# A change to a kernel

A Trainium2 kernel in raw Bass. Each change is traced through the code before it is run; then its result is given, and at the end why.

## The inputs

From the reference program:

~~~python
kernel_name = 'mk_macaron_d2_jaxref_r8_6f1f97'
~~~

The reference program's inputs, by name, type and shape:

~~~text
L0_attn_x: float32 [2, 512, 256]
L0_attn_w_qkv: float32 [256, 768]
L0_attn_w_out: float32 [256, 256]
L0_attn_ln_scale: float32 [16]
L0_attn_ln_bias: float32 [16]
L0_ffn_weight: float32 [256, 256]
L0_ffn_lora_A: float32 [8, 16, 256]
L0_ffn_lora_B: float32 [8, 256, 16]
L0_ffn_router_w: float32 [8, 256]
L1_attn_Wq: float32 [256, 256]
L1_attn_Wk: float32 [256, 256]
L1_attn_Wv: float32 [256, 256]
L1_attn_Wo: float32 [256, 256]
L1_attn_lambda_q1: float32 [8]
L1_attn_lambda_k1: float32 [8]
L1_attn_lambda_q2: float32 [8]
L1_attn_lambda_k2: float32 [8]
L1_attn_subln_weight: float32 [16]
L1_ffn_gate_w: float32 [32, 256]
L1_ffn_w1: float32 [32, 256, 176]
L1_ffn_w2: float32 [32, 176, 256]
L1_ffn_w3: float32 [32, 256, 176]
L1_ffn_sw1: float32 [256, 352]
L1_ffn_sw2: float32 [352, 256]
L1_ffn_sw3: float32 [256, 352]
~~~

## The kernel

This version passes the check below. Parts that the changes do not touch are left out, as marked.

~~~python
from contextlib import ExitStack
import concourse.bass as bass
from concourse import mybir
F32 = mybir.dt.float32
BF16 = mybir.dt.bfloat16
U32 = mybir.dt.uint32
ALU = mybir.AluOpType
ACT = mybir.ActivationFunctionType
AX_X = mybir.AxisListType.X
P = 128
B, N, D = 2, 512, 256
T = B * N // P
TB = N // P
# ... lines 14 to 38 left out
    def link(self, ins):
        ins.then_inc(self.sem, 1)
        self.n += 1
        self.eng.wait_ge(self.sem, self.n)
def macaron_kernel(nc, d, out):
    ctx = ExitStack()
    with ctx:
# ... lines 46 to 51 left out
        xbuf = nc.dram_tensor("xbuf", [SLOTS, ROW], F32, kind="Internal").ap()
# ... lines 53 to 73 left out
        ones = sb("ones", [P, P], BF16)
# ... lines 75 to 82 left out
        lam = sb("lam", [P, 8])
# ... lines 84 to 104 left out
        one = sb("one", [P, 1])
# ... lines 106 to 112 left out
        mkb = sb("mkb", [P, T, NE], BF16)
# ... lines 114 to 151 left out
        XB = [take(stack_mem, 2 * ROW).rearrange("p (s r) -> p s r", s=2) for _ in range(NB)]
        W2E = [take(stack_mem, 512).rearrange("p (i n) -> p i n", i=2) for _ in range(NB)]
        XBT = [take(stack_mem, 512).rearrange("p (c s) -> p c s", c=C) for _ in range(2)]
        OB = [take(stack_mem, 512).rearrange("p (s n) -> p s n", s=2) for _ in range(NB)]
        at[0] = 0
        HSH = [take(e_mem, SI) for _ in range(2)]
        GSH = [take(e_mem, SI) for _ in range(2)]
        GTS = take(e_mem, 3 * P).rearrange("p (k t) -> p k t", k=3)
        at[0] = 0
        HEA = [take(e_mem, CAP) for _ in range(2)]
        HEC = [take(e_mem, CAP)[0:IC, :] for _ in range(2)]
        GEA = [take(e_mem, CAP) for _ in range(NB)]
        GEC = [take(e_mem, P) for _ in range(NB)]
        at[0] = 0
        WFF = WF[:, :, :].rearrange("p c n -> p (c n)")
        rms = take(WFF, 4 * P).rearrange("p (k h) -> p k h", k=4)
        HSQ = [take(WFF, P).rearrange("p (t d) -> p t d", t=TB) for _ in range(2)]
        PAIRED = 26
        AHEAD = 28
        UNITS = 16
        SIDE_ROW = dict(xt0=200, xt1=204, out0=212, out1=216, ln0=236, ln1=240, route=256)
        def row_bank(z):
            return 3 + (z + sum(at_row <= z for at_row in SIDE_ROW.values())) % 3
# ... lines 175 to 181 stand in the diff
            turns = [0, 1, 2]
            for step in range(8 * TB):
                uses = [((step, hp), ("u0_square", 2 * step + hp + 1)) for hp in range(2)]
                side = SIDE0.get((step // TB, step % TB))
                if side:
                    uses.append((side, SIDE0_FREE[side]))
                for key, release in uses:
                    r = turns.pop(0)
                    place[key], free[key] = 2 * r, last.get(r)
# ... lines 191 to 197 stand in the diff
        FLOG = [PS[:, 2 * h + 1, P:2 * P].rearrange("p (t e) -> p t e", t=TB) for h in range(2)]
        LOG = [[PS[:, bank, P:2 * P].rearrange("p (t e) -> p t e", t=TB) for bank in banks] for banks in ((4, 6), (side_bank("route"), 6))]
        POS = [[PS[:, bank, o:o + TB * NE].rearrange("p (t e) -> p t e", t=TB) for bank, o in where]
               for where in (((5, 0), (7, 0)), ((side_bank("route"), 2 * P), (7, 0)))]
        LOGITS = ((4, 6), (side_bank("route"), 6))
        MT = PS[0:3 * MU, 7, 0:N // 2].bitcast(BF16)
        STORED = 16 * (3 + KPARTS)
        STACK = 16 * 2 * len(RUNS)
        names = """ident_in x_in0 x_in1 x_in2 x_in3 ffw_in attn0_in attn1_in shared_in sw13_in w13_in const_in lam_in
        pool_const init_rows dve_self pool_self final_store
        ln_var0 ln_rstd0 xn_ready0 xt_psum0 xt_ready0 ln_var1 ln_rstd1 xn_ready1 xt_psum1 xt_ready1
        ff_pad ff_log ff_lcopy ff_lt ff_shift ff_exp ff_a ff_acopy ff_g ff_gt ff_z ff_out ff_done
        a0_proj a0_v a0_rope a0_sum a0_total a0_mean a0_center a0_square a0_var a0_rstd a0_norm a0_full
        sp_psum sp_high sp_rest sp_mid sp_parts sp_stored00 sp_stored01 sp_stored10 sp_stored11
        u0_scores u0_square u0_far u0_masked u0_e u0_av u0_os u0_ot u0_rec u0_rows u0_va
        att_ready0 att_ready1 wo_psum0 wo_psum1 res_done0 res_done1
        a1_v_psum a1_v stack_pad01 stack_pad23 lam_sum lam_exp rms_var rms_rstd u1_sq u1_sum w13_tail
        u1_max u1_maxed u1_split u1_mt u1_mr u1_mrow
        u1_scores u1_exp u1_av u1_os u1_ot u1_rec u1_rows u1_diff u1_va
        g_log0 g_lcopy0 g_lt0 g_shift0 g_exp0 g_mask0 g_pos0 g_weight0
        g_log1 g_lcopy1 g_lt1 g_shift1 g_exp1 g_mask1 g_pos1 g_weight1 g_copy g_scatter0 g_scatter1
        s_h s_silu s_g s_gt_psum s_gt s_out s_y y_stored
        e_xb0 e_xb1 e_xb2 e_xb3 e_w20 e_w21 e_w22 e_w23 e_meta e_xbt_psum e_xbt
        e_h e_silu e_g e_out e_ob y_added0 y_added1 y_sum""".split()
        S = {n: sem(n) for n in names}
# ... lines 223 to 228 left out
        def _(sp):
# ... lines 230 to 259 left out
            def load_stack(n, slot, g, b):
                w = parts[n].shape[4]
                for first, count, cq, ck in RUNS:
                    for dst, x, c in ((QS, 0, cq), (KS, 1, ck)):
                        src = parts[n][x, b, bass.ds(g * MU, MU), c:c + count, :, :]
                        sp.dma_start(dst[slot][w * first:w * (first + count), :, :],
# ... lines 266 to 310 left out
                    load_tokens(e + 1)
                    load_down(e - 2)
                    load_down(e - 1)
                    if e == 12:
                        load_weights(ROUTE // SI, NE * C, "w13_tail")
                load_down(NE - 2)
                load_down(NE - 1)
            def load_sum(n):
                for k, dst in enumerate((X, XN)):
                    sp.wait_ge(S[f"y_added{k}"], 16 * NE * (n + 1))
                    for q in range(4):
                        sp.dma_start(dst[:, 2 * q:2 * q + 2, :], y_dram[n][k][2 * P * q:2 * P * (q + 1), :]
                                     .rearrange("(t p) d -> p t d", p=P)).then_inc(S[f"x_in{q}"], 16)
            def store_half(n, b, h):
                for c in range(3):
                    store_part(n, b, h, c)
            def load_unit0(u):
                b, g = u // 4, u % 4
                if g % 2 == 0:
                    parts_stored(0, b, g // 2)
                if u >= 2:
                    sp.wait_ge(S["u0_scores"], 8 * u - 8)
                load_stack(0, 2 + u % 2, g, b)
            store_half(0, 0, 0)
# ... lines 335 to 344 stand in the diff
            for b in range(B):
                sp.wait_ge(S[f"wo_psum{b}"], 2)
            sp.dma_start(SW13, d["sw13"]).then_inc(S["sw13_in"], 16)
            sp.dma_start(WA[:, :, :], d["wa1"]).then_inc(S["attn1_in"], 16)
            experts(0)
            load_sum(0)
            def clear_slots(lo, hi):
                for s in range(2):
                    sp.dma_start(slots[:, lo:hi, s, D:], bc(empty[:, s, D:], [P, hi - lo, ROW - D], 1)).then_inc(S["init_rows"], 16)
            def max_rows(u, slot):
                sp.wait_ge(S["u1_mr"], u + 1)
                sp.dma_start(QS[slot][96:99, :, :], mr[:, :]).then_inc(S["u1_mrow"], 16)
            def load_unit(u):
                load_stack(1, u % 4, u % 8, u // 8)
            store_half(1, 0, 0)
            parts_stored(1, 0, 0)
            load_unit(0)
            store_half(1, 0, 1)
            load_unit(1)
            load_unit(2)
            max_rows(0, 0)
            load_unit(3)
            store_half(1, 1, 0)
# ... lines 368 to 395 left out
        def _(pe):
            mm = nc.tensor.matmul
# ... lines 398 to 406 left out
            def keep_busy(n, bank):
                for _ in range(n):
                    nc.tensor.transpose(PS[:, bank, 0:P], ident[:, :], ident[:, :])
# ... lines 410 to 415 left out
                pe.wait_ge(S[f"xt_ready{b}"], 2 * turn + i + 1)
            def xt(c, t):
                return XT[:, c, t * P:(t + 1) * P]
            def tile_logits(bank, b, weights):
                for c in range(C):
                    for i in range(TB):
                        last = mm(PS[32 * i:32 * i + 32, bank, 0:P], weights[:, c, :], xt(c, TB * b + i),
                                  start=(c == 0), stop=(c == C - 1), skip_group_check=True)
                return last
            def ff_logits(n, b):
                xt_wait(LN_TURN[2 * n], b, 1)
                tile_logits(2 * b + 1, b, WF[:, :, D + LE * RANK:]).then_inc(S["ff_log"], 1)
            def ff_turn_logits(n, b):
                pe.wait_ge(S["ff_lcopy"], 2 * n + b + 1)
                nc.tensor.transpose(PS[:, 2 * b + 1, P:2 * P], lgt[:, b, :], ident[:, :]).then_inc(S["ff_lt"], 1)
            def ff_lora(n, b):
                for c in range(C):
                    last = mm(PS[:, 2 * b, :], WF[:, c, D:D + LE * RANK], XT[:, c, b * N:(b + 1) * N],
                              start=(c == 0), stop=(c == C - 1))
                last.then_inc(S["ff_a"], 1)
            def ff_turn_gates(n, b):
                pe.wait_ge(S["ff_acopy"], 2 * n + b + 1)
                pe.wait_ge(S["ff_g"], 2 * n + b + 1)
# ... lines 439 to 446 stand in the diff
            def ff_add(n, b):
                pe.wait_ge(S["ff_z"], 2 * n + b + 1)
                for i in range(TB):
                    last = mm(PS[:, 4 + 2 * b + i // 2, (i % 2) * D:(i % 2 + 1) * D], ZS[b][:, i * P:(i + 1) * P], LB[:, :],
                              start=False, stop=True, skip_group_check=True)
                    if i % 2:
                        last.then_inc(S["ff_out"], 1)
            def ffn0_rest(n):
                ff_lora(n, 0)
                ff_logits(n, 1)
                ff_lora(n, 1)
                ff_turn_logits(n, 1)
                ff_turn_gates(n, 0)
                ff_base(0)
                ff_turn_gates(n, 1)
                ff_add(n, 0)
                ff_base(1)
                ff_add(n, 1)
            def ffn0():
                ln_transposes(0, 0)
                ln_pair(0, 1, 0)
                pe.wait_ge(S["ffw_in"], 32)
                pe.wait_ge(S["ff_pad"], 1)
                ff_logits(0, 0)
                ln_pair(0, 1, 1)
                ff_turn_logits(0, 0)
                ffn0_rest(0)
            def out_tile(k, b, i, h, bank=None):
                xt_wait(2 + 4 * k, b, i)
                for c in range(C):
                    last = mm(PS[:, 4 + 2 * b + i if bank is None else bank, h * D:(h + 1) * D], xt(c, TB * b + 2 * i + h), WA[:, c, 3 * D:],
                              start=(c == 0), stop=(c == C - 1))
                if h:
                    last.then_inc(S[f"wo_psum{b}"], 1)
            def out_pair(k, b, i, bank=None):
                for h in range(2):
                    out_tile(k, b, i, h, bank)
# ... lines 484 to 491 stand in the diff
                keep_busy(6, 1)
                ln_transposes(3, 0)
                pe.wait_ge(S["shared_in"], 32)
                route_logits(0, 0)
                turn_logits(0, 0)
                positions(0, 0)
                ln_transposes(2, 1)
                ff_logits(1, 1)
                ff_lora(1, 1)
                ff_turn_logits(1, 1)
                ff_base(1)
                ff_turn_gates(1, 1)
                ff_add(1, 1)
                ln_transposes(3, 1)
# ... lines 506 to 511 stand in the diff
                    out_pair(1, 1, i)
                first_half(1, 1)
                for i in range(2):
# ... lines 515 to 521 stand in the diff
                pe.wait_ge(S["pool_const"], 4)
                for s in range(T + 3):
                    if s == 1:
                        ln_transposes(1, 1)
                        pe.wait_ge(S["ff_done"], 4)
                    if s < T:
                        xt_wait(LN_TURN[1], s // TB, s % TB // 2)
                        if s >= 2:
                            pe.wait_ge(S["a0_rope"], s - 1)
                            pe.wait_ge(S["a0_v"], s - 1)
                        for o, lo, hi in ((4, 0, 2 * D), (5, 2 * D, 3 * D)):
                            for c in range(C):
                                last = mm(PS[:, o + 2 * (s % 2), 0:hi - lo], xt(c, s), WA[:, c, lo:hi],
                                          start=(c == 0), stop=(c == C - 1))
                        last.then_inc(S["a0_proj"], 1)
                    t = s - 3
                    if t == T - 1:
                        pe.wait_ge(S["a0_rope"], T)
                        pe.wait_ge(S["a0_v"], T)
                        keep_busy(8, 4)
                    if t >= 0:
                        pe.wait_ge(S["a0_norm"], t + 1)
                        if t >= 2:
                            pe.wait_ge(S["a0_full"], t - 1)
                        for x in range(4):
                            last = nc.tensor.transpose(PS[:, t % 2, x * P:(x + 1) * P], Y4[t % 4][:, x * P:(x + 1) * P],
                                                       ident[:, :])
                        last.then_inc(S["sp_psum"], 1)
                def ring(key):
                    if RING_FREE[key]:
                        pe.wait_ge(S[RING_FREE[key][0]], RING_FREE[key][1])
# ... lines 553 to 567 stand in the diff
                def scores(u, j, hp):
                    slot = 2 + u % 2
                    if u == 0 and j == 0 and hp == 0:
                        pe.wait_ge(S["a0_full"], T)
                    bank = ring((TB * u + j, hp))
                    if j == 0 and hp == 0:
                        pe.wait_ge(stk[slot], STACK * (u // 2 + 1))
                    for k in range(2):
                        m = 2 * hp + k
                        last = mm(PS[:, bank + k, 0:N - j * P], KS[slot][:, m, j * P:(j + 1) * P],
                                  QS[slot][:, m, j * P:N], start=True, stop=True)
                    last.then_inc(S["u0_scores"], 1)
                def av(u, j):
                    pe.wait_ge(S["u0_e"], 4 * u + j + 1)
                    if j == 0:
                        pe.wait_ge(S["u0_far"], u + 1)
                        pe.wait_ge(S["u0_va"], u + 1)
                        if u:
                            pe.wait_ge(S["u0_os"], u)
                    for m in range(MU):
                        last = mm(PS[32 * m:32 * m + 32, 6, j * P:N], VA[:, u % 2, j, m, :],
                                  EJ[j][:, m, 0:N - j * P], start=(j == 0), stop=(j == TB - 1),
                                  skip_group_check=True)
                    last.then_inc(S["u0_av"], 1)
# ... lines 592 to 600 left out
                        for hp in range(2):
                            scores(u, j, hp)
                        if j == 0 and u:
                            av(u - 1, 1)
                        elif j == 1 and u:
                            av(u - 1, 2)
                            av(u - 1, 3)
                        elif j == 2 and u:
                            turn_rows(u - 1)
                        elif j == 3:
                            av(u, 0)
                        post_first(u, j)
                for j in range(1, TB - 1):
                    av(7, j)
                pe.wait_ge(S["u0_square"], 64)
                ff_logits(1, 0)
                av(7, TB - 1)
                ff_turn_logits(1, 0)
                turn_rows(7)
                ff_lora(1, 0)
            def route_logits(n, b):
                xt_wait(LN_TURN[3 + 2 * n], b, 1)
                tile_logits(LOGITS[n][b], b, GW).then_inc(S[f"g_log{b}"], 1)
# ... lines 624 to 636 stand in the diff
                for k in range(2):
                    if t >= 2:
                        pe.wait_ge(S["s_g"], q - 1)
                    for c in range(C):
                        last = mm(PS[:, 2 * k + t % 2, 0:SI], xt(c, t), SW13[:, c, k * SI:(k + 1) * SI],
                                  start=(c == 0), stop=(c == C - 1))
                last.then_inc(S["s_h"], 1)
            def shared(n):
                def turn_gated(t):
                    q = n * T + t
                    pe.wait_ge(S["s_g"], q + 1)
                    if t >= 1:
                        pe.wait_ge(S["s_gt"], q)
                    for k in range(3):
                        w = min(P, SI - k * P)
                        last = nc.tensor.transpose(PS[0:w, 4, k * P:(k + 1) * P], GSH[t % 2][:, k * P:k * P + w], ident[:, :])
                    last.then_inc(S["s_gt_psum"], 1)
                def second_half(t):
                    q = n * T + t
                    pe.wait_ge(S["s_gt"], q + 1)
                    if t >= 1:
                        pe.wait_ge(S["s_y"], q)
                    for k in range(3):
                        w = min(P, SI - k * P)
                        last = mm(PS[:, 5, 0:D], GTS[0:w, k, :], SW2[0:w, k, :], start=(k == 0), stop=(k == 2))
                    last.then_inc(S["s_out"], 1)
                if n == 0:
# ... lines 664 to 666 left out
                    positions(0, 1)
# ... lines 668 to 673 left out
            def experts(n):
# ... lines 675 to 687 left out
                def up_part(e, x, lo, width, to):
                    for c in range(C):
                        last = mm(PS[0:width, 2 + 2 * (e % 2) + x, to:to + CAP], weights(e, c, lo, width), XBT[e % 2][:, c, :],
# ... lines 691 to 703 left out
                def down_pair(e):
# ... lines 705 to 709 left out
                    for x in range(2):
                        k = (e + x) % NB
                        for s in range(2):
                            mm(PS[:, 6 + s, x * D:(x + 1) * D], GEA[k][0:IA, s * P:(s + 1) * P], W2E[k][0:IA, 0, :],
                               start=(x == 0), stop=False, skip_group_check=True)
                    for x in range(2):
                        k = (e + x) % NB
                        for s in range(2):
                            rows = slice(s * IC, (s + 1) * IC)
                            last = mm(PS[:, 6 + s, x * D:(x + 1) * D], GEC[k][rows, :], W2E[k][rows, 1, :],
                                      start=False, stop=True, skip_group_check=True)
                    last.then_inc(S["e_out"], 2)
                def down_one(e):
# ... lines 723 to 727 left out
                    for s in range(2):
                        mm(PS[:, bank + s, o:o + D], GEA[k][0:IA, s * P:(s + 1) * P], W2E[k][0:IA, 0, :], start=True, stop=False)
                    for s in range(2):
                        rows = slice(s * IC, (s + 1) * IC)
                        last = mm(PS[:, bank + s, o:o + D], GEC[k][rows, :], W2E[k][rows, 1, :], start=False, stop=True)
# ... lines 733 to 735 left out
                if n == 0:
                    keep_busy(24, 3)
                for r in range(2):
                    pe.wait_ge(S[f"g_scatter{r}"], (n + 1) * 4 * TOPK * 16)
                keep_busy(12, 3)
# ... lines 741 to 749 left out
            def attn1():
                pe.wait_ge(S["y_sum"], 1)
                keep_busy(16, 4)
                ln_transposes(4, 0)
                pe.wait_ge(S["attn1_in"], 16)
                def project(r):
# ... lines 756 to 759 left out
                    for c in range(C):
                        last = mm(PS[:, 6 + r % 2, :], WA[:, c, x * D + half * P:x * D + (half + 1) * P],
                                  XT[:, c, b * N:(b + 1) * N], start=(c == 0), stop=(c == C - 1))
                    last.then_inc(S["sp_psum"], 1)
                def project_v(t):
                    if t >= 2:
                        pe.wait_ge(S["a1_v"], t - 1)
                    for c in range(C):
                        last = mm(PS[:, t % 2, 0:D], xt(c, t), WA[:, c, 2 * D:3 * D], start=(c == 0), stop=(c == C - 1))
# ... lines 769 to 779 left out
                def row_scores(z):
# ... lines 781 to 785 left out
                    mm(PS[:, row_bank(z), :], QS[slot][0:96, x % MU, x // MU * P:(x // MU + 1) * P], KS[slot][0:96, x % MU, :],
# ... lines 787 to 795 left out
                def av(u, j):
                    pe.wait_ge(S["u1_exp"], 16 * u + 4 * j + 4)
                    for m in range(MU):
                        last = mm(PS[32 * m:32 * m + 32, 6, :], VA[:, u % 2, j, m // 2, :], E[j % 2][:, m, :],
                                  start=(j == 0), stop=(j == TB - 1), skip_group_check=True)
# ... lines 801 to 806 left out
                def post_first(u, j, m):
                    at_y = (u, j, m)
                    if at_y == (10, 2, 3):
                        bank_free(side_bank("xt0"), SIDE_ROW["xt0"], "xt0")
                        transpose_pair(6, 0, 0, S["att_ready0"], 1, side_bank("xt0"))
                    elif at_y == (10, 3, 3):
                        bank_free(side_bank("xt1"), SIDE_ROW["xt1"], "xt1")
                        transpose_pair(6, 0, 1, S["att_ready0"], 2, side_bank("xt1"))
                    elif at_y == (11, 1, 3):
                        bank_free(side_bank("out0"), SIDE_ROW["out0"], "out0")
                        out_pair(1, 0, 0, side_bank("out0"))
                    elif at_y == (11, 2, 3):
                        bank_free(side_bank("out1"), SIDE_ROW["out1"], "out1")
                        out_pair(1, 0, 1, side_bank("out1"))
                    elif at_y == (12, 3, 3):
                        bank_free(side_bank("ln0"), SIDE_ROW["ln0"], "ln0")
                        ln_pair(5, 0, 0, side_bank("ln0"))
                    elif at_y == (13, 0, 3):
                        bank_free(side_bank("ln1"), SIDE_ROW["ln1"], "ln1")
                        ln_pair(5, 0, 1, side_bank("ln1"))
                    elif at_y == (14, 0, 3):
                        bank_free(side_bank("route"), SIDE_ROW["route"], "route")
                        route_logits(1, 0)
                    elif at_y == (14, 1, 1):
                        turn_logits(1, 0)
                    elif at_y == (14, 3, 3):
                        positions(1, 0)
                def unit(u):
                    pe.wait_ge(S["u1_mrow"], 16 * u + 16)
                    pe.wait_ge(S["u1_va"], u + 1)
                    for j in range(TB):
# ... lines 838 to 845 left out
                        for m in range(MU):
# ... lines 847 to 849 left out
                            mm(PS[:, y % 3, :], KS[u % 4][0:99, m, j * P:(j + 1) * P], QS[u % 4][0:99, m, :],
# ... lines 851 to 888 left out
            keep_busy(14, 7)
# ... lines 890 to 899 left out
        def _(dve):
            ch = Chain(dve, S["dve_self"])
            v = nc.vector
            def stats(q):
                for t in (2 * q, 2 * q + 1):
                    last = v.bn_stats(st[:, t, :], X[:, t, :])
                return last
# ... lines 907 to 910 left out
            def moments(n, b):
                tiles = slice(TB * b, TB * b + TB)
# ... lines 913 to 915 left out
                ch.link(v.tensor_scalar(rv[:, tiles], mv[:, tiles, 1], EPS, None, ALU.add))
                v.reciprocal(rv[:, tiles], rv[:, tiles]).then_inc(S[f"ln_var{b}"], 1)
# ... lines 918 to 946 left out
            def ff_residual(n, b):
# ... lines 948 to 952 left out
                for i in range(2):
                    dve.wait_ge(S["ff_done"], 4 * n + 2 * b + i + 1)
                    last = stats(2 * b + i)
# ... lines 956 to 967 left out
            def ffn0():
                for q in range(4):
                    dve.wait_ge(S[f"x_in{q}"], 16)
                    last = stats(q)
# ... lines 972 to 981 left out
            def add_pair(k, b, i, bank):
                dve.wait_ge(S[f"wo_psum{b}"], 2 * k + i + 1)
                x2 = X[:, TB * b + 2 * i:TB * b + 2 * i + 2, :]
                v.tensor_tensor(x2, PS[:, bank, :].rearrange("p (t d) -> p t d", t=2), x2, ALU.add)\
                    .then_inc(S[f"res_done{b}"], 1)
            def all_stats(k, b):
                for i in range(2):
                    dve.wait_ge(S[f"res_done{b}"], 2 * k + i + 1)
                    last = stats(2 * b + i)
                ch.link(last)
            def residual(k, b):
                for i in range(2):
                    add_pair(k, b, i, 4 + 2 * b + i)
                all_stats(k, b)
            def lambda_sums():
                dve.wait_ge(S["lam_in"], 80)
                ch.link(v.tensor_tensor(lam[:, :], lamv[:, 0, :], lamv[:, 1, :], ALU.mult))
                ch.link(v.tensor_reduce(m4[:, 0:1], lam[:, :], AX_X, ALU.add))
                ch.link(v.tensor_tensor(lam[:, :], lamv[:, 2, :], lamv[:, 3, :], ALU.mult))
                v.tensor_reduce(m4[:, 1:2], lam[:, :], AX_X, ALU.add).then_inc(S["lam_sum"], 1)
            def lambda_full():
                dve.wait_ge(S["lam_exp"], 1)
                ch.link(v.scalar_tensor_tensor(lam[:, 0:1], lam[:, 2:3], -LAMBDA_INIT, lam[:, 1:2], ALU.add, ALU.subtract))
                ch.link(v.tensor_scalar(subw[:, :], subw[:, :], 1.0 - LAMBDA_INIT, None, ALU.mult))
            def post0():
                ff_shift(1, 0)
                ff_gates(1, 0)
                ff_weigh(1, 0)
                ff_residual(1, 0)
                moments(3, 0)
                norm(3, 0)
                add_pair(0, 1, 0, 6)
                add_pair(0, 1, 1, 7)
                all_stats(0, 1)
# ... lines 1016 to 1023 stand in the diff
                ff_residual(1, 1)
                moments(3, 1)
                norm(3, 1)
                lambda_sums()
                shift(0, 1)
                choose(0, 1)
# ... lines 1030 to 1036 stand in the diff
                choose(1, 1)
                place(1, 1)
            def attn0():
                dve.wait_ge(S["const_in"], 16 * 7)
                def remainder(t):
                    rest(t, t % 2, FULL[t % 2].rearrange("p (x t) -> p x t", x=4),
                         PT[t // TB][0][:, :, (t % TB) * P:(t % TB + 1) * P], 4)
                def scale(t):
                    y = Y4[t % 4].rearrange("p (h e) -> p h e", e=HD)
                    dve.wait_ge(S["a0_rstd"], t + 1)
                    ch.link(v.reciprocal(hs4[:, t % 2, :], hs4[:, t % 2, :]))
                    v.tensor_tensor(y, y, bc(hs4[:, t % 2, :], [P, 32, HD], 2), ALU.mult).then_inc(S["a0_norm"], 1)
                for s in range(T + 3):
                    if s < T:
                        r, i = s % 2, s % TB
                        dve.wait_ge(S["a0_proj"], s + 1)
                        if s >= 2:
                            dve.wait_ge(S["a0_sum"], s - 1)
                        qk = PS[:, 4 + 2 * r, :].rearrange("p (h x e) -> p h x e", x=2, e=HD // 2)
                        t2 = RT2[r].rearrange("p (h x e) -> p h x e", x=2, e=HD // 2)
                        v.tensor_tensor(RT1[r].rearrange("p (h e) -> p h e", e=HD),
                                        PS[:, 4 + 2 * r, :].rearrange("p (h e) -> p h e", e=HD),
                                        bc(rope_c[:, i, :], [P, 32, HD], 1), ALU.mult)
                        for x in range(2):
# ... lines 1061 to 1103 left out
                for u in range(8):
                    for j in range(TB):
# ... lines 1106 to 1108 left out
                        if (u, j) == (6, 0):
                            add_pair(0, 0, 0, RING["out"])
                        elif (u, j) == (6, 1):
                            add_pair(0, 0, 1, RING["out"] + 1)
# ... lines 1113 to 1130 left out
            def choose(n, h):
# ... lines 1132 to 1142 left out
                v.tensor_scalar(mkb[:, t4, :], rpe[:, :, 0:NE], 1.5, None, ALU.is_gt).then_inc(S[f"g_mask{h}"], 1)
                v.tensor_scalar(mk[:, :, :], rpe[:, :, 0:NE], 1.5, None, ALU.is_gt)
                ch.link(v.tensor_tensor(wt[:, :, :], probs, bc(rs8[:, t4], [P, TB, NE], 2), ALU.mult))
            def place(n, h):
                t4 = slice(TB * h, TB * h + TB)
                dve.wait_ge(S[f"g_pos{h}"], n + 1)
                ch.link(v.scalar_tensor_tensor(mk[:, :, :], POS[n][h], float(CAP), mk[:, :, :], ALU.is_lt, ALU.mult))
                v.tensor_tensor(rpe[:, :, 0:NE], POS[n][h], bc(slot0[:, :], [P, TB, NE], 1), ALU.add)
                ch.link(v.tensor_tensor(wt[:, :, :], wt[:, :, :], mk[:, :, :], ALU.mult))
                ch.link(v.tensor_tensor(mk[:, :, :], rpe[:, :, 0:NE], mk[:, :, :], ALU.mult))
                for t in range(TB * h, TB * h + TB):
                    last = v.max(out=s8[:, t, :], in_=mk[:, t - TB * h, :])
                ch.link(last)
                ch.link(v.tensor_scalar(s8z[:, t4, :], s8[:, t4, :], 0.0, SKIP, ALU.is_equal, ALU.mult))
                if n:
                    dve.wait_ge(S["g_scatter0"], 4 * TOPK * 16)
                    dve.wait_ge(S["g_scatter1"], 4 * TOPK * 16)
                ch.link(v.scalar_tensor_tensor(idx[:, t4, :], s8[:, t4, :], -1.0, s8z[:, t4, :], ALU.add, ALU.add))
                v.tensor_copy(SRC[:, t4, D:D + 1], tok[:, t4].unsqueeze(2))
                v.tensor_copy(SRC[:, t4, D + 1:ROW], wt[:, :, :]).then_inc(S[f"g_weight{h}"], 1)
# ... lines 1163 to 1211 left out
            def attn1():
                for b in range(B):
                    for q in (2 * b, 2 * b + 1):
                        add_sums(0, q)
                        dve.wait_ge(S["y_sum"], q + 1)
                        last = stats(q)
# ... lines 1218 to 1272 left out
                def row_difference(u):
# ... lines 1274 to 1276 left out
                    v.scalar_tensor_tensor(head_rows(b, g).rearrange("p i (h e) -> p i h e", h=2),
                                           two[:, :, :, 1, :], lam[:, 0:1], two[:, :, :, 0, :], ALU.mult, ALU.add)\
                        .then_inc(S["u1_diff"], 1)
                def post_first(u, j, k):
# ... lines 1281 to 1286 left out
                    elif at_z == (11, 2, 1):
                        add_pair(1, 0, 0, side_bank("out0"))
                    elif at_z == (11, 3, 1):
                        add_pair(1, 0, 1, side_bank("out1"))
# ... lines 1291 to 1300 left out
                    elif at_z == (14, 3, 3):
                        place(1, 0)
# ... lines 1303 to 1352 left out
        def _(act):
            act_fn = nc.scalar.activation
            def evacuate_pair(turn, b, i, bank, scale=1.0):
                act.wait_ge(S[f"xt_psum{b}"], 2 * turn + i + 1)
                q = 2 * b + i
                act_fn(XT[:, :, q * 256:(q + 1) * 256], PS[:, bank, :].rearrange("p (c t) -> p c t", c=C), ACT.Copy,
# ... lines 1359 to 1362 left out
            def deviation(n, b):
                tiles = slice(TB * b, TB * b + TB)
                act.wait_ge(S[f"ln_var{b}"], n + 1)
                act_fn(rstd[:, tiles], rv[:, tiles], ACT.Sqrt).then_inc(S[f"ln_rstd{b}"], 1)
            def ff_copy_logits(n, b):
                act.wait_ge(S["ff_log"], 2 * n + b + 1)
                act_fn(lgt[:, b, :], PS[:, 2 * b + 1, 0:P], ACT.Copy).then_inc(S["ff_lcopy"], 1)
            def ff_exp(n, b):
                act.wait_ge(S["ff_shift"], 2 * n + b + 1)
                act_fn(ep[:, :, 0:LE], el[:, :, :], ACT.Exp).then_inc(S["ff_exp"], 1)
            def ff_copy_lora(n, b):
                act.wait_ge(S["ff_a"], 2 * n + b + 1)
                act_fn(ZF[b], PS[:, 2 * b, :], ACT.Copy).then_inc(S["ff_acopy"], 1)
# ... lines 1376 to 1391 left out
            def copy_logits(n, h):
                act.wait_ge(S[f"g_log{h}"], n + 1)
                act_fn(lgt[:, h, :], PS[:, LOGITS[n][h], 0:P], ACT.Copy).then_inc(S[f"g_lcopy{h}"], 1)
            def exp(n, h):
                probs = pe_[:, TB * h:TB * h + TB, 0:NE]
                act.wait_ge(S[f"g_shift{h}"], n + 1)
                act_fn(probs, probs, ACT.Exp).then_inc(S[f"g_exp{h}"], 1)
            def copy_rows(h):
                for t in range(TB * h, TB * h + TB):
                    act_fn(SRC[:, t, 0:D], XN[:, t, :], ACT.Copy).then_inc(S["g_copy"], 1)
            def post0():
                deviation(3, 0)
                evacuate_xt(LN_TURN[3], 0)
                copy_logits(0, 0)
                exp(0, 0)
                deviation(2, 1)
                copy_rows(0)
                evacuate_xt(LN_TURN[2], 1)
                ff_copy_logits(1, 1)
                ff_exp(1, 1)
                ff_copy_lora(1, 1)
                deviation(3, 1)
                evacuate_xt(LN_TURN[3], 1)
                copy_logits(0, 1)
                copy_rows(1)
                exp(0, 1)
                act.wait_ge(S["lam_sum"], 1)
                act_fn(lam[:, 1:3], m4[:, 0:2], ACT.Exp).then_inc(S["lam_exp"], 1)
            def post1():
# ... lines 1421 to 1431 stand in the diff
                act.wait_ge(S["sp_rest"], q + 1)
                act_fn(dst, R1[r].rearrange("p (x t) -> p x t", x=n), ACT.Copy).then_inc(S["sp_mid"], 1)
            def attn0():
                act.wait_ge(S["attn0_in"], 48)
                act.wait_ge(S["pool_const"], 4)
                def root(t):
                    act.wait_ge(S["a0_var"], t + 1)
                    if t >= 2:
                        act.wait_ge(S["a0_norm"], t - 1)
                    act_fn(hs4[:, t % 2, :], hs3[:, t % 2, :], ACT.Sqrt, bias=epsv[:, 0:1], scale=1.0 / HD).then_inc(S["a0_rstd"], 1)
                for s in range(T + 4):
                    if T < s < T + 2:
                        root(s - 2)
                    if s < T:
                        act.wait_ge(S["a0_proj"], s + 1)
                        act_fn(V[:, s, :], PS[:, 5 + 2 * (s % 2), 0:D], ACT.Copy).then_inc(S["a0_v"], 1)
                    if s == 0:
                        evacuate_xt(LN_TURN[1], 1)
                    t = s - 3
                    if 0 <= t < T:
                        act.wait_ge(S["sp_psum"], t + 1)
                        if t >= 2:
                            act.wait_ge(S["sp_rest"], t - 1)
                        act_fn(FULL[t % 2], PS[:, t % 2, :], ACT.Identity, bias=lnsb[:, 1:2], scale=lnsb[:, 0:1])\
# ... lines 1456 to 1460 left out
                    if 0 <= t < T:
# ... lines 1462 to 1464 left out
                        act_fn(hs2[:, t % 2, :], hs1[:, t % 2, :], ACT.Copy, scale=1.0 / HD).then_inc(S["a0_mean"], 1)
# ... lines 1466 to 1471 left out
                    if 0 <= t < T:
                        act.wait_ge(S["a0_center"], t + 1)
                        if t >= 2:
                            act.wait_ge(S["a0_var"], t - 1)
                        act_fn(SQ[t % 2], Y4[t % 4], ACT.Square).then_inc(S["a0_square"], 1)
                def output(u):
                    act.wait_ge(S["u0_av"], 4 * u + 4)
                    if u >= 2:
                        act.wait_ge(S["u0_ot"], u - 1)
                    act_fn(OS[:, u % 2, :], PS[:, 6, :], ACT.Copy).then_inc(S["u0_os"], 1)
                for u in range(8):
                    for j in range(TB):
                        if u == 0 and j == 1:
                            act.wait_ge(S["sp_parts"], T)
                        for hp in range(2):
                            pair = 8 * u + 2 * j + hp
                            bank = RING[(TB * u + j, hp)]
                            act.wait_ge(S["u0_scores"], pair + 1)
                            if u:
                                act.wait_ge(S["u0_av"], 4 * (u - 1) + j + 1)
                            act_fn(EJ[j][:, 2 * hp:2 * hp + 2, 0:N - j * P], PS[:, bank:bank + 2, 0:N - j * P],
                                   ACT.Square).then_inc(S["u0_square"], 1)
                        if j == 1:
                            if u:
                                output(u - 1)
# ... lines 1497 to 1503 stand in the diff
                            deviation(2, 0)
                        elif (u, j) == (7, 3):
                            for i in range(2):
                                evacuate_pair(LN_TURN[2], 0, i, RING["ln"] + i)
                ff_copy_logits(1, 0)
                output(7)
                ff_exp(1, 0)
                ff_copy_lora(1, 0)
                evacuate_xt(2, 1)
            def shared(n):
                def silu(t):
                    q = n * T + t
                    act.wait_ge(S["s_h"], q + 1)
                    if t >= 2:
                        act.wait_ge(S["s_g"], q - 1)
                    act_fn(HSH[t % 2], PS[:, t % 2, 0:SI], ACT.Silu).then_inc(S["s_silu"], 1)
                silu(0)
                silu(1)
                for t in range(T):
                    q = n * T + t
                    act.wait_ge(S["s_gt_psum"], q + 1)
                    if t:
                        act.wait_ge(S["s_out"], q)
                    act_fn(GTS[:, 0:2, :], PS[:, 4, 0:2 * P].rearrange("p (k t) -> p k t", k=2), ACT.Copy)
                    act_fn(GTS[0:SI - 2 * P, 2, :], PS[0:SI - 2 * P, 4, 2 * P:3 * P], ACT.Copy).then_inc(S["s_gt"], 1)
                    if t + 2 < T:
                        silu(t + 2)
            def experts(n):
                def weigh(e):
# ... lines 1533 to 1537 left out
                    for s in range(2):
                        res = PS[:, s, 0:D] if e == NE - 1 else PS[:, 6 + s, e % 2 * D:(e % 2 + 1) * D]
                        last = act_fn(OB[k][:, s, :], res, ACT.Copy, scale=meta_w[:, m, s:s + 1])
                    last.then_inc(S["e_ob"], 1)
                def silu(e):
# ... lines 1543 to 1545 left out
                    act_fn(HEC[e % 2], PS[0:IC, 2 + 2 * (e % 2), CAP:2 * CAP], ACT.Silu).then_inc(S["e_silu"], 1)
                    act_fn(HEA[e % 2][0:IA, :], PS[0:IA, 2 + 2 * (e % 2), 0:CAP], ACT.Silu).then_inc(S["e_silu"], 1)
# ... lines 1548 to 1555 left out
            def attn1():
                act.wait_ge(S["e_xbt_psum"], NE)
                act.wait_ge(S["e_meta"], NE)
                act_fn(stack_mem[64:96, 0:4096], ident[64:96, 0:1].broadcast_to([32, 4096]), ACT.Copy)
                for r in range(2):
                    last = act_fn(KS[r][96:128, :, :].rearrange("p m t -> p (m t)"), one[96:128, 0:1].broadcast_to([32, MU * N]),
# ... lines 1562 to 1565 left out
                for r in (2, 3):
                    last = act_fn(KS[r][96:128, :, :].rearrange("p m t -> p (m t)"), one[96:128, 0:1].broadcast_to([32, MU * N]),
# ... lines 1568 to 1577 left out
                def copy_v(t):
                    act.wait_ge(S["a1_v_psum"], t + 1)
                    act_fn(V[:, t, :], PS[:, t % 2, 0:D], ACT.Copy).then_inc(S["a1_v"], 1)
                def max_rows(w):
# ... lines 1582 to 1584 left out
                    act_fn(mr[:, :], MT, ACT.Copy).then_inc(S["u1_mr"], 1)
                def output(u):
# ... lines 1587 to 1589 left out
                    act_fn(OS[:, u % 2, :], PS[:, 6, :], ACT.Copy).then_inc(S["u1_os"], 1)
                def rms_root(b):
                    h = slice(TB * 16 * b, TB * 16 * (b + 1))
                    act.wait_ge(S["rms_var"], b + 1)
                    act_fn(rms[:, 0:2, h], rms[:, 0:2, h], ACT.Sqrt).then_inc(S["rms_rstd"], 1)
                def post_first(u, j, m):
                    at_y = (u, j, m)
                    if at_y == (10, 0, 1):
                        rms_root(0)
                    elif at_y == (10, 3, 0):
                        evacuate_pair(6, 0, 0, side_bank("xt0"), subw[:, 0:1])
                    elif at_y == (11, 0, 0):
                        evacuate_pair(6, 0, 1, side_bank("xt1"), subw[:, 0:1])
                    elif at_y == (12, 1, 3):
                        deviation(5, 0)
                    elif at_y == (13, 0, 0):
                        evacuate_pair(LN_TURN[5], 0, 0, side_bank("ln0"))
                    elif at_y == (13, 1, 0):
                        evacuate_pair(LN_TURN[5], 0, 1, side_bank("ln1"))
                    elif at_y == (14, 1, 0):
                        copy_logits(1, 0)
                    elif at_y == (14, 2, 1):
                        exp(1, 0)
                    elif at_y == (14, 3, 3):
                        copy_rows(0)
                def unit(u):
                    for j in range(TB):
                        if 4 * u + j >= 2:
                            act.wait_ge(S["u1_av"], 4 * u + j - 1)
                        for m in range(MU):
                            y = 16 * u + 4 * j + m
                            act.wait_ge(S["u1_scores"], y + 1)
                            act_fn(E[j % 2][:, m, :], PS[:, y % 3, :], ACT.Exp, scale=SCALE1).then_inc(S["u1_exp"], 1)
# ... lines 1623 to 1647 left out
                act_fn(lam[:, 4:5], one[:, 0:1], ACT.Exp)
# ... lines 1649 to 1662 left out
        def _(pool):
# ... lines 1664 to 1675 left out
            p.memset(ones[:, :], 1.0)
            p.memset(one[:, :], 1.0)
# ... lines 1678 to 1682 left out
            def attn0():
# ... lines 1684 to 1700 left out
                for u in range(8):
# ... lines 1702 to 1705 left out
                    p.tensor_tensor(VA[:, par, :, :, 0:HD], src, one[:, :].unsqueeze(2).unsqueeze(3)
# ... lines 1707 to 1730 left out
            def attn1():
# ... lines 1732 to 1738 left out
                def stage_v(u):
# ... lines 1740 to 1743 left out
                    p.tensor_tensor(VA[:, par, :, 0:2, 0:HD], src, one[:, :].unsqueeze(2).unsqueeze(3)
                                    .broadcast_to([P, TB, 2, HD]), ALU.mult).then_inc(S["u1_va"], 1)
                def split_maxima(w):
# ... lines 1747 to 1750 left out
                    ch.link(p.tensor_tensor(mp[:, :, 0, :], neg, bc(one[:, :], [P, TB, MU], 2), ALU.mult))
                    ch.link(p.tensor_tensor(nmr[:, :, :], neg, mp[:, :, 0, :], ALU.subtract))
                    ch.link(p.tensor_tensor(mp[:, :, 1, :], nmr[:, :, :], bc(one[:, :], [P, TB, MU], 2), ALU.mult))
# ... lines 1754 to 1784 left out
def kernel(**inputs):
# ... lines 1786 to 1809 left out
    arrays["mask"] = np.triu(np.ones((P, P), f))
    arrays["trif"] = np.triu(np.ones((P, P), f), 1)
# ... lines 1812 to 1828 left out
~~~

## The check

Each version is built for the chip and then run in the instruction-level simulator with its race detector on. The run must end, and the outputs must be finite and agree with the reference within bounds. A version can fail by a data race, a semaphore race, a deadlock, NaN or inf, wrong values, a read of memory that it has not written, or a refusal by the build. The simulator fills memory that was never written with NaN and refuses most reads of bytes that still belong to an earlier tile.

## Change 1, to the kernel above

~~~diff
--- before.py
+++ after.py
@@ -175,7 +175,7 @@
         def side_bank(name):
             z = SIDE_ROW[name]
             return 3 + (z + sum(at_row < z for at_row in SIDE_ROW.values())) % 3
-        SIDE0 = {(5, 1): "xt", (5, 3): "out", (7, 2): "ln"}
+        SIDE0 = {(5, 2): "xt", (6, 0): "out", (7, 3): "ln"}
         SIDE0_FREE = dict(xt=("xt_ready0", 6), out=("res_done0", 2), ln=("xt_ready0", 8))
         def ring_table():
             place, free, last = {}, {}, {}
@@ -191,7 +191,7 @@
                     last[r] = release
                     if key != "out":
                         turns.append(r)
-                if step == 6 * TB + 1:
+                if step == 6 * TB + 2:
                     turns.append(place["out"] // 2)
             return place, free
         RING, RING_FREE = ring_table()
@@ -335,10 +335,11 @@
             load_unit0(0)
             load_unit0(1)
             store_half(0, 0, 1)
+            load_unit0(2)
             store_half(0, 1, 0)
-            load_unit0(2)
+            load_unit0(3)
             store_half(0, 1, 1)
-            for u in range(3, 8):
+            for u in range(4, 8):
                 load_unit0(u)
             load_weights(0, SCRATCH, "w13_in")
             load_weights(SCRATCH, ROUTE // SI, "w13_in")
@@ -439,8 +440,8 @@
                 for i in range(TB):
                     last = nc.tensor.transpose(PS[:, 2 * b, i * P:(i + 1) * P], ZS[b][:, i * P:(i + 1) * P], ident[:, :])
                 last.then_inc(S["ff_gt"], 1)
-            def ff_base(b):
-                for i in range(TB):
+            def ff_base(b, tiles=range(TB)):
+                for i in tiles:
                     for c in range(C):
                         mm(PS[:, 4 + 2 * b + i // 2, (i % 2) * D:(i % 2 + 1) * D], xt(c, TB * b + i), WF[:, c, 0:D],
                            start=(i % 2 == 0 and c == 0), stop=False, skip_group_check=True)
@@ -484,8 +485,9 @@
             def post0():
                 for i in range(2):
                     transpose_pair(2, 1, i, S["u0_rows"], 8)
+                ff_base(0, range(2))
                 ff_turn_gates(1, 0)
-                ff_base(0)
+                ff_base(0, range(2, TB))
                 ff_add(1, 0)
                 for i in range(2):
                     out_pair(0, 1, i)
@@ -506,6 +508,7 @@
                 route_logits(0, 1)
                 turn_logits(0, 1)
             def post1():
+                keep_busy(16, 6)
                 for i in range(2):
                     transpose_pair(6, 1, i, S["att_ready1"], i + 1, 4 + i)
                 for i in range(2):
@@ -515,7 +518,9 @@
                     ln_pair(5, 1, i, 4 + i)
                 route_logits(1, 1)
                 turn_logits(1, 1)
-                positions(1, 1)
+                pe.wait_ge(S["res_done1"], 4)
+                count_first(1)
+                positions(1, 1, TB)
             def attn0():
                 ln_transposes(1, 0)
                 pe.wait_ge(S["attn0_in"], 48)
@@ -553,15 +558,15 @@
                     return RING[key]
                 def post_first(u, j):
                     at_y = (u, j)
-                    if at_y == (5, 1):
+                    if at_y == (5, 2):
                         bank = ring("xt")
                         for i in range(2):
                             transpose_pair(2, 0, i, S["u0_rows"], 4, bank + i)
-                    elif at_y == (5, 3):
+                    elif at_y == (6, 0):
                         out_pair(0, 0, 0, ring("out"))
-                    elif at_y == (6, 0):
+                    elif at_y == (6, 1):
                         out_pair(0, 0, 1, RING["out"] + 1)
-                    elif at_y == (7, 2):
+                    elif at_y == (7, 3):
                         bank = ring("ln")
                         for i in range(2):
                             ln_pair(2, 0, i, bank + i)
@@ -624,13 +629,17 @@
             def turn_logits(n, b):
                 pe.wait_ge(S[f"g_lcopy{b}"], n + 1)
                 nc.tensor.transpose(PS[:, LOGITS[n][b], P:2 * P], lgt[:, b, :], ident[:, :]).then_inc(S[f"g_lt{b}"], 1)
-            def positions(n, h):
+            def count_first(n):
+                for i in range(TB):
+                    for k in range(TB):
+                        mm(POS[n][1][:, i, :], ones[:, :], mkb[:, k, :], start=(k == 0), stop=False, skip_group_check=True)
+            def positions(n, h, first=0):
                 pe.wait_ge(S[f"g_mask{h}"], n + 1)
                 for i in range(TB):
                     t = TB * h + i
-                    for k in range(t + 1):
+                    for k in range(first, t + 1):
                         last = mm(POS[n][h][:, i, :], (ones if k < t else tri)[:, :], mkb[:, k, :],
-                                  start=(k == 0), stop=(k == t))
+                                  start=(k == 0), stop=(k == t), skip_group_check=True)
                 last.then_inc(S[f"g_pos{h}"], 1)
             def first_half(n, t):
                 q = n * T + t
@@ -1016,8 +1025,8 @@
                 moments(2, 1)
                 shift(0, 0)
                 choose(0, 0)
+                place(0, 0)
                 norm(2, 1)
-                place(0, 0)
                 ff_shift(1, 1)
                 ff_gates(1, 1)
                 ff_weigh(1, 1)
@@ -1030,7 +1039,11 @@
                 place(0, 1)
                 lambda_full()
             def post1():
-                residual(1, 1)
+                for i in range(2):
+                    add_pair(1, 1, i, 6 + i)
+                    dve.wait_ge(S["res_done1"], i + 3)
+                    last = stats(2 + i)
+                ch.link(last)
                 moments(5, 1)
                 norm(5, 1)
                 shift(1, 1)
@@ -1421,11 +1434,12 @@
                 for i in range(2):
                     evacuate_pair(6, 1, i, 4 + i, subw[:, 0:1])
                 deviation(5, 1)
+                act_fn(lam[:, 4:5], one[:, 0:1], ACT.Exp)
                 for i in range(2):
                     evacuate_pair(LN_TURN[5], 1, i, 4 + i)
                 copy_logits(1, 1)
+                exp(1, 1)
                 copy_rows(1)
-                exp(1, 1)
             def split_high(q, dst, full):
                 act_fn(dst, full, ACT.Copy).then_inc(S["sp_high"], 1)
             def split_mid(q, r, dst, n):
@@ -1497,7 +1511,7 @@
                             far = EJ[0][:, :, P:N]
                             act.wait_ge(S["u0_square"], 8 * u + 2)
                             act_fn(far, far, ACT.Square).then_inc(S["u0_far"], 1)
-                        if (u, j) == (5, 2):
+                        if (u, j) == (5, 3):
                             for i in range(2):
                                 evacuate_pair(2, 0, i, RING["xt"] + i)
                         elif (u, j) == (7, 0):
~~~

### Trace

1. The diff by hunk.
- `SIDE0` moves xt to (5,2), out to (6,0), ln to (7,3). The out pair returns to `turns` after step 26. Touches PSUM pairs 0/1, 2/3, 4/5.
- sp issues `load_unit0(2)` ahead of both batch-1 stores and `load_unit0(3)` ahead of the second.
- `ff_base` takes `tiles`; `post0` on PE runs tiles 0,1 (bank 4) before `ff_turn_gates(1, 0)`.
- PE `post1`: `keep_busy(16, 6)` is added; the last positions become a wait on `res_done1`, `count_first(1)` and `positions(1, 1, TB)`.
- PE `post_first` moves with `SIDE0`.
- `count_first` is new; `positions` gets `first` and `skip_group_check`.
- DVE `post0`: `place(0, 0)` goes before `norm(2, 1)`. DVE `post1`: adds and stats interleave.
- ACT `post1`: an Exp into `lam[:, 4:5]`; `exp(1, 1)` before `copy_rows(1)`. ACT xt evacuation moves to (5,3).

2. Ring table by hand. Steps 0 to 21 make 44 uses of three turns, so step 22 starts at turn 2: hp0→2, hp1→0, xt→1. Step 23: 2, 0. Step 24: 1, 2, out→0, whose free entry is `("u0_square", 48)`, the last square from banks 0/1. Steps 25 and 26 use 1, 2; then 0 is appended. Step 27: 1, 2. Step 28: hp0→0 with `("res_done0", 2)`. Step 29: 2, 0; step 30: 1, 2; step 31: 0, 1, ln→2 with `u0_square` 62. The second out tile goes to bank 1 at step 25, before turn 0 comes back. No bank is handed out while occupied.

3. Can the moved side work deadlock? Step 24 hp0 waits `xt_ready0` ≥ 6. ACT raises it at (5,3) after squares that need only scores (5,3) and `u0_av` ≥ 20, and `av(4,3)` was issued at PE (5,1). The out pair at (6,0) needs `xt_ready0` ≥ 5, already covered. DVE `add_pair` at (6,0) and (6,1) waits `wo_psum0` 1 and 2. PE gives 1 at (6,0) after `av(5,1)` (`u0_e` ≥ 22), and 2 at (6,1) after `av(5,3)` (`u0_e` ≥ 24); all those belong to unit 5 of the DVE loop. The cycle does not form. The DVE lines that run `moments(2, 0)` are left out.

4. ln at (7,3) sits in banks 4,5, and `ff_base(0, ...)` later writes them. `ff_logits(1, 0)` first does `xt_wait(LN_TURN[2], b, 1)`, which is `xt_ready0` ≥ 8, raised by the ACT copies out of banks 4 and 5. That also covers the early `ff_base(0, range(2))`, and its XT reads. The last scores there were squared by `pe.wait_ge(S["u0_square"], 64)`. Splitting keeps one start per bank: i=0 in bank 4, i=2 in bank 5.

5. sp order: `load_unit0(2)` waits `u0_scores` ≥ 8 and `load_unit0(3)` waits ≥ 16 before the respective batch-1 stores. Units 0 and 1 are batch 0 and use slots 2 and 3, already loaded; their scores need `a0_full` ≥ T. No printed wait of theirs names `sp_stored10` or `sp_stored11`. `load_unit0(4)` still follows both batch-1 stores. The body of `parts_stored` is left out.

6. DVE `place(0, 0)` now waits `g_pos0` ahead of `norm(2, 1)`. PE runs `positions(0, 0)` before `ln_transposes(2, 1)`, so it does not need that norm. `choose` ends with a linked `wt`, and `mk` was issued ahead of it on the in-order queue. Closed by program order on PE.

7. DVE `post1`: `res_done1` holds 2 after layer 0; the waits are 3 and 4, equal to `2 * k + i + 1`; `stats(2 + i)` is `2 * b + i`; banks 6 and 7 are `4 + 2 * b + i`. Same work, reordered.

8. ACT: `lam` is [P, 8]; column 4 is not `lam[:, 0:1]`, which DVE reads, and `one` is filled once by Pool. `exp(1, 1)` waits `g_shift1`, which depends on `g_lcopy1`, issued earlier on ACT, not on `copy_rows(1)`. Legal and acyclic.

9. `keep_busy(16, 6)`: bank 6 held unit 15's output, read by ACT's `act_fn(OS[:, u % 2, :], PS[:, 6, :], ...)`. The PE lines turning OS are left out, so the wait that would order this is not printed. The later `out_pair` on bank 6 starts fresh.

10. `count_first(1)`: is bank 7 free? `POS[1][1]` is bank 7 from column 0. `res_done1` ≥ 4 means DVE's read of bank 7 has finished. Operands: `mkb[:, 0..3]` come from `choose(1, 0)`, and `positions(1, 0)` on PE already waited `g_mask0` ≥ 2. `ones` is BF16 from Pool. Access and order are sound.

11. Does the partial count survive? The loop is i outer, k inner, `start=(k == 0)`. The Trainium skill's PSUM page says a start matmul clears the written bits of the whole 2 KiB bank on the quadrants it writes, leaving data; a later matmul without start overwrites where the bit is clear.
- i=0: k=0 clears bank 7's bits and writes region 0 (columns 0 to NE-1); k=1,2,3 add. Region 0 has the right count, bits set.
- i=1: k=0 start clears the entire bank, region 0 included, then sets region 1.
- i=2 does the same, clearing regions 0 and 1; i=3 clears 0, 1 and 2. At the end only region 3 has its bits set.

12. Then `positions(1, 1, TB)` has first=4, so `start=(k == 0)` is never true.
- i=0, t=4: k=4 with `tri` finds region 0 clear and overwrites. The count of tiles 0 to 3 is lost.
- i=1, t=5: k=4 (`ones`) overwrites region 1; k=5 adds. The count is lost again.
- i=2, t=6: k=4 overwrites; lost.
- i=3, t=7: bits set, all add; correct.
Could something between set those bits again? Only a wait on `g_mask1` stands between. `skip_group_check=True` removes a group check and does not alter the start flag. Elsewhere two column ranges kept open together in one bank get one start: `start=(i % 2 == 0 and c == 0)` and `start=(x == 0)`.

13. In the old loop every region finished all k before the next start, so cleared bits did no harm. `positions(0, h)` and `positions(1, 0)` keep that form.

14. Consequence: `place(1, 1)` forms slots for tiles 4, 5 and 6 as if batch 0 had used none. They collide with slots given to tiles 0 to 3, and the capacity test `is_lt` sees small counts. Scattered rows overwrite each other, so an overwritten token loses that expert's output. All numbers stay finite, and 384 tokens of layer 1 plus those they displace are affected. The collisions could also show as a DRAM conflict between the two scatters, but their issue lines are left out.

15. Weighing: ring moves, load moves and reorderings close. `keep_busy` on bank 6 rests on unseen lines. The lost counts in step 12 are certain on every schedule and raise no error, so the forecast is finite, wrong outputs.

Verdict before the run: it gives wrong values (chance of passing: 4 in 100).

### Result

The version failed with a data race.

~~~text
RaceCondition: Single-core race (core 0)
WRITE(xbuf) without proper synchronization with prior op WRITE(xbuf) that updates g_scatter0 to 400, but this WRITE only waited on g_scatter0 >= 384. Both are SDMA packets (numbered per (queue, engine) ring, over the whole run, in the order their producers registered them): prior is packet #112 on SWDGE queue 0 (qPoolDynamic) engine 7; current is packet #136 on SWDGE queue 0 (qPoolDynamic) engine 0: different SDMA engines of one queue, and nothing but a waited semaphore orders packets across engines. Remedy: wait the earlier DMA's semaphore before issuing the later one, or keep every packet of [cut]
Prior Instruction I-10616 :  PL DMACopy out=[dt.float32@xbuf_set:[[289, 8192], [1, 289]]] in=[dt.float32@W13_set+19712:[[22528, 128], [1, 289]], dt.uint32@idx_set:[[64, 128], [1, 1]], R[Pool_val_8191_10614]] queue=qPoolDynamic mode=Copy oob_is_err=False cce_op=AluOpType.bypass single_packet=False ant_dge_precooked=False  update:S[g_scatter0]+=16
Current Instruction I-10693 :  PL DMACopy out=[dt.float32@xbuf_set:[[289, 8192], [1, 289]]] in=[dt.float32@W13_set+20868:[[22528, 128], [1, 289]], dt.uint32@idx_set+32:[[64, 128], [1, 1]], R[Pool_val_8191_10691]] queue=qPoolDynamic mode=Copy oob_is_err=False cce_op=AluOpType.bypass single_packet=False ant_dge_precooked=False  update:S[g_scatter0]+=16
~~~

## Trying a fix

Steps 11, 12 and 14 found this fault. Both writes to `xbuf` are layer 1's: source offsets 19712 and 20868 differ by four rows of 289, and `idx_set+32` is tile 4's. Tile 4's slots collide with tile 0's. One start for bank 7 must precede all four column ranges.

~~~diff
--- before.py
+++ after.py
@@ -633,5 +633,5 @@
                 for i in range(TB):
                     for k in range(TB):
-                        mm(POS[n][1][:, i, :], ones[:, :], mkb[:, k, :], start=(k == 0), stop=False, skip_group_check=True)
+                        mm(POS[n][1][:, i, :], ones[:, :], mkb[:, k, :], start=(i == 0 and k == 0), stop=False, skip_group_check=True)
             def positions(n, h, first=0):
                 pe.wait_ge(S[f"g_mask{h}"], n + 1)
~~~

The single start clears bank 7 on all four quadrants. Ranges 1 to 3 then find clear bits at k=0, overwrite, and keep their counts for `positions(1, 1, TB)` to add to. The slots of the two batches become disjoint again, as before the change. The remaining risk is a fault that this one hid, above all in the order of `keep_busy(16, 6)` against left-out reads of bank 6; most such races would have been reported earlier in the run. Chance of passing: 90 in 100.

The patched version passed the check.

The run confirms the single start in `count_first`; the patched version was not run on a chip. The patch cures the fault and keeps the whole change, with no wait added. "must precede" is too strong: the PSUM page also allows, on trn2, a VectorE memset to zero with no start at all. The fear about `keep_busy(16, 6)` was a guess at left-out lines. No run tested the other hunks alone.

## Why change 1 failed

The rule is on the Trainium skill's PSUM page: start clears the written bits of the whole bank on its quadrants, so ranges kept open together can share only one. Before the change, distinct slots protected the unordered scatters. On a chip (not run) the bits behave the same on trn2, so the counts would be wrong, and nothing orders packets across engines, so the row left by a collision would be arbitrary.

The trace in hindsight. Steps 11 and 12 reached the cause, and step 14 even named the collision, but set it aside as something that "could also show as a DRAM conflict between the two scatters". Step 15 then ranked "finite, wrong outputs" first, as if the damage would be met only at the final comparison.

The printed code pointed the other way. In layer 1 `place` waits for `4 * TOPK * 16` on `g_scatter0` and `g_scatter1`, the totals of the earlier layer, and gives each kept token and expert a slot of its own. Once slots repeat, two unordered writes can hit one row of `xbuf`, and the race detector stops the run before any output is compared.

To carry over. When accumulation is split so that several column regions of one PSUM bank stay open together on the same quadrants, allow start only on the first matmul there, or, on trn2, on none after a VectorE memset of the regions to zero. If the damaged values become scatter indices, check whether distinct rows were the only thing that kept the DMA writes apart, because the race can then be met before the wrong values.
